# A change to a kernel

A Trainium2 kernel in raw Bass. Each change is traced through the code before it is run; then its result is given, and at the end why.

## The inputs

From the reference program:

~~~python
kernel_name = 'mk_gnn_preln_d4_gnn_r8_d6eeb2'
~~~

The reference program's inputs, by name, type and shape:

~~~text
x: float32 [1250, 512]
src: int32 [21250]
dst: int32 [21250]
edge_attr_128: float32 [21250, 128]
edge_weight: float32 [21250]
edge_weight1: float32 [21250, 1]
L0_gnn_W_self: float32 [512, 512]
L0_gnn_W_neigh: float32 [512, 512]
L0_gnn_bias: float32 [512]
L0_gnn_gamma: float32 [512]
L0_gnn_beta: float32 [512]
L1_gnn_W1: float32 [512, 256]
L1_gnn_b1: float32 [256]
L1_gnn_W2: float32 [256, 512]
L1_gnn_b2: float32 [512]
L2_gnn_W1: float32 [512, 640]
L2_gnn_b1: float32 [512]
L2_gnn_W2: float32 [512, 512]
L2_gnn_b2: float32 [512]
L2_gnn_W_ih: float32 [1536, 512]
L2_gnn_W_hh: float32 [1536, 512]
L2_gnn_b_ih: float32 [1536]
L2_gnn_b_hh: float32 [1536]
L2_gnn_gamma: float32 [512]
L2_gnn_beta: float32 [512]
L2_gnn_run_mean: float32 [512]
L2_gnn_run_var: float32 [512]
L3_gnn_W: float32 [512, 512]
L3_gnn_b: float32 [512]
~~~

## The kernel

This version passes the check below. Parts that the changes do not touch are left out, as marked.

~~~python
from contextlib import ExitStack
import numpy as np
import concourse.bass as bass
from concourse import mybir
F32 = mybir.dt.float32
I32 = mybir.dt.int32
F32R = mybir.dt.float32r
BF16 = mybir.dt.bfloat16
ALU = mybir.AluOpType
ACT = mybir.ActivationFunctionType
AX_X = mybir.AxisListType.X
P = 128
N = 1250
E = 21250
D = 512
DH = 256
DE = 128
# ... lines 18 to 22 left out
COL = 8
J = -(-(JV + 1) // COL) * COL
PAIR = 2 * P
CELLS = NT * NT
CELL_CHUNKS = (E + CELLS * (P - 1)) // P
CELL_CHUNKS = -(-CELL_CHUNKS // 8) * 8
DST_PAIRS = -(-((E + NT * (PAIR - 1)) // PAIR) // 4) * 4
DST_CHUNKS = 2 * DST_PAIRS
AW = CELLS * P
SPARE = 2
SPAN = 512 // (CELLS + 1)
SPANS = -(-J // SPAN)
EW = DE + 4
# ... lines 36 to 39 left out
GROUP = 8
WIDE = 2 * GROUP
SPLIT = 0
TURN = 8
EARLY = CELL_CHUNKS // TURN // COL
def at_least(eng, semaphore, value):
    if not isinstance(value, int) or value > 0:
        eng.wait_ge(semaphore, value)
def numbered(names):
    return {name: n for n, name in enumerate(names)}
def build_gnn(nc, x_in, src_in, dst_in, attr_in, w_in, w1_in, w_self, w_neigh, b0, gamma0, beta0,
              w1_1, b1_1, w2_1, b2_1, w1_2, b1_2, w2_2, b2_2, w_ih, w_hh, b_ih, b_hh,
              gamma2, beta2, mean2, var2, w_3, b_3, out):
    cell_rows = nc.dram_tensor("cell_rows", (P * (CELL_CHUNKS + SPARE), 4), F32, kind="Internal").ap()
# ... lines 54 to 67 left out
    with ExitStack() as ctx:
        def sb(name, shape, dt=F32):
            return ctx.enter_context(nc.sbuf_tensor(name, shape, dt))
        def sem(name):
            return ctx.enter_context(nc.semaphore(name))
# ... lines 73 to 89 left out
        erowT = sb_behind(low.shape[1] + 6 * KT * D + GROUP * (D + EW), "erowT", [P, 2, 4, P], F32R)
# ... lines 91 to 103 left out
        cellm = free[:, 0:CELL_CHUNKS * 4].rearrange("p (c w) -> p c w", c=CELL_CHUNKS)
# ... lines 105 to 110 left out
        ident = sb("ident", [P, P])
# ... lines 112 to 123 left out
        places_at = sb("places_at", [1, CELL_CHUNKS + DST_PAIRS], I32)
        cell_at = places_at[:, 0:CELL_CHUNKS]
        dst_at = places_at[:, CELL_CHUNKS:]
        gidx = sb("gidx", [P, 2 * SPAN], I32)
        cring = tiles[:, 3, 0:2 * SPAN * 4].rearrange("p (a c w) -> p a c w", a=2, c=SPAN)
        pb = [ctx.enter_context(nc.psum_tensor(f"pb{n}", [P, 512], F32)) for n in range(8)]
        adj3 = adj.rearrange("p (m c d) -> p m c d", m=2, c=CELLS)
        wst = g[:, 0:2 * KT * 640].rearrange("p (b k f) -> p b k f", b=2, k=KT)
        B1 = CELLS + 1
        B2 = NT + 1
        O_PARTS = [0, 9, 18, 27, SPANS]
        BATCHES = [0, 2, 6, 14, 24, SPANS]
# ... lines 136 to 172 left out
        before = temp(B1)
# ... lines 174 to 222 left out
        def edge_rows(k, n=1):
            bank = erow if k % WIDE < GROUP else erow_far
            return bank[:, k % GROUP:k % GROUP + n]
# ... lines 226 to 235 left out
        assert acur[0] <= 2 * CELLS * P
# ... lines 237 to 287 left out
        dst_hot, weighted = sem("dst_hot"), sem("weighted")
# ... lines 289 to 309 left out
        g_landed = [sem(f"g_landed{k}") for k in range(GROUP)]
        erow_landed = [sem(f"erow_landed{k}") for k in range(WIDE // 4)]
        turned, turned_read = sem("turned"), sem("turned_read")
        hot_distance = sem("hot_distance")
        edge_mm, msg_added, high_ready, msg_ready = sem("edge_mm"), sem("msg_added"), sem("high_ready"), sem("msg_ready")
        hot_ready, summed, sums_added = sem("hot_ready"), sem("summed"), sem("sums_added")
        gru_loaded = sem("gru_loaded")
        weight_high, weight_low = sem("weight_high"), sem("weight_low")
        p_high, p_low = sem("p_high"), sem("p_low")
        w3_high, w3_low, agg_low_ready = sem("w3_high"), sem("w3_low"), sem("agg_low_ready")
        part_turned, part_high, part_low = sem("part_turned"), sem("part_high"), sem("part_low")
        b1_loaded = sem("b1_loaded")
        w1e_loaded = sem("w1e_loaded")
        w1e_rounded, w1e_split = sem("w1e_rounded"), sem("w1e_split")
        row_split = sem("row_split")
        vec2_loaded = sem("vec2_loaded")
        gate_in, gate_out = sem("gate_in"), sem("gate_out")
        x_done = sem("x_done")
        stored = sem("stored")
        blocks = [("w1h", 0), ("hh0", 0), ("hh1", 1), ("hh2", 2), ("w3", 0), ("ih0", 0), ("ih1", 1), ("ih2", 2),
# ... lines 330 to 336 stand in the diff
        for n, (name, third) in enumerate(blocks):
            act_jobs += [("w", n, k) for k in range(5 if n == 0 else KT)]
            if name[0:2] == "ih":
                act_jobs += [("m", third, k) for k in range(KT)] + [("c", third)]
        for t in range(NT + 1):
            act_jobs += ([("hsT", t)] if t < NT else []) + ([("zs", t - 1)] if t else [])
        h1_jobs = ["deg0", "deg1", ("h1T", 0)]
        for t in range(NT):
            h1_jobs += ([("h1T", t + 1)] if t + 1 < NT else []) + [("g1", t)]
        act_jobs += h1_jobs + [("a1T", t) for t in range(NT)]
        act_jobs += [("h2T", t) for t in range(NT)]
        act_jobs += [("agg3T", t) for t in range(NT)]
        A = numbered(act_jobs)
        dve_jobs = ["before", "total"] + [("slot", g) for g in range(SPANS)] + ["prefix2", "tables"] + [("ys", t) for t in range(NT)]
        def sums_then(a, y):
            order = [(a, 0), (a, 1)]
            for t in range(NT):
                order += ([(a, t + 2)] if t + 2 < NT else []) + [(y, t)]
            return order
        dve_jobs += [("y0", t) for t in range(NT)]
        dve_jobs += [("x1", t) for t in range(NT)] + sums_then("a1", "y1")
        dve_jobs += [("p2", t) for t in range(NT)]
        for t in range(NT):
            dve_jobs += [("hn", t), ("r", t), ("z", t), ("in", t)]
        dve_jobs += sums_then("agg3", "y3")
        V = numbered(dve_jobs)
        root_jobs = [("he", t) for t in range(NT)]
        for t in range(NT):
            root_jobs += [("y0", t), ("h1", t)] + (["dinv"] if t == DINV_AFTER else [])
        root_jobs += [(kind, t) for t in range(NT) for kind in ("n1", "h2")] + ["bn"] + [("h3", t) for t in range(NT)]
        ROOT = numbered(root_jobs)
        FIRST_ROWS = [5, 6, 7, 8, 0, 1, 2, 3, 4]
        PARTS3 = numbered([("matrix", 0)] + [("row", k) for k in FIRST_ROWS] + [("matrix", 1), ("row", 9)]
                          + [("matrix", t) for t in range(2, NT)])
        wj = {b: A[("w", b, KT - 1 if b else 4)] + 1 for b in range(len(blocks))}
        raw_src = {"w1h": w1_2, "ih0": w_ih, "ih1": w_ih, "ih2": w_ih, "hh0": w_hh, "hh1": w_hh,
                   "hh2": w_hh, "w3": w_3, "self": w_self, "neigh": w_neigh}
        def act_bank(job):
            return pb[A[job] % 4]
        def dve_bank(job):
# ... lines 377 to 382 stand in the diff
        def store_weights(sp, n):
            sp.wait_ge(act_read, wj[n])
            if n == 0:
                sp.dma_start(w1e_dram, tiles[:, 0]).then_inc(wt_stored[0], 16)
            sp.dma_start(wt_dram[blocks[n][0]], ws[:, n % 2].rearrange("p k f -> p (k f)")).then_inc(wt_stored[n % 2], 16)
        @block.sync
        def _(sp):
            def column(dst, src1d, done):
                sp.dma_start(dst[:, 0:JV], src1d[0:JV * P].rearrange("(p j) -> p j", j=JV)).then_inc(done, 16)
                sp.dma_start(dst[0:REST, JV:JV + 1], src1d[JV * P:E].rearrange("(p j) -> p j", j=1)).then_inc(done, 16)
            sp.wait_ge(const_ready, 1)
            column(srci, src_in, ends_loaded)
            column(dsti, dst_in, ends_loaded)
            column(wt_t, w_in, edges_loaded)
            column(w1t_t, w1_in.rearrange("e a -> (e a)"), edges_loaded)
            sp.wait_ge(zero_ready, 1)
            zc = (CELL_CHUNKS + SPARE) * 4
            sp.dma_start(cell_rows.rearrange("(p c) w -> p (c w)", p=P), h.rearrange("p t d -> p (t d)")[:, 0:zc]).then_inc(cells_zeroed, 16)
            for k in range(KT):
                sp.dma_start(b2_col[:, k:k + 1], b2_2[k * P:(k + 1) * P].rearrange("(p a) -> p a", a=1)).then_inc(b2_loaded, 16)
# ... lines 403 to 407 left out
            for n, (name, third) in enumerate(blocks):
                if n >= 2:
                    sp.wait_ge(for_act, wj[n - 2])
                wide = DE + D if name == "w1h" else D
# ... lines 412 to 419 left out
                if n == len(blocks) - 1:
                    sp.wait_ge(b2_ready, 1)
                    for k, v in enumerate((b0, gamma0, beta0)):
                        sp.dma_start(vec[:, k], v.rearrange("(a f) -> a f", a=1).to_broadcast([P, D])).then_inc(vec_loaded, 16)
# ... lines 424 to 444 left out
            sp.dma_start(free[:, 0:CELL_CHUNKS * 4],
                         cell_rows.rearrange("(p c) w -> p (c w)", p=P)[:, 0:CELL_CHUNKS * 4]).then_inc(cells_loaded, 16)
            edge_v = attr_in[0:JV * P, :].rearrange("(p j) f -> p j f", j=JV)
            for q in range(2):
                sp.dma_start(ering[:, 4 * q:4 * q + 4, 0:DE], edge_v[:, 4 * q:4 * q + 4, :]).then_inc(e_loaded[q], 16)
# ... lines 450 to 457 left out
            turns = J // COL
            def edge_turn(i, last):
                for q in range(2):
                    for k in range(4 * q, 4 * q + 4):
                        sp.wait_ge(e_scattered[k], 16 * i)
                    if not last or q == 0:
                        sp.dma_start(ering[:, 4 * q:4 * q + 4, 0:DE],
                                     edge_v[:, bass.ds(COL * i + 4 * q, 4), :]).then_inc(e_loaded[q], 16)
                    else:
                        k = JV - COL * i
                        sp.dma_start(ering[:, 4:k, 0:DE], edge_v[:, COL * i + 4:JV, :]).then_inc(e_loaded[q], 16)
                        sp.dma_start(ering[0:REST, k, 0:DE], attr_in[JV * P:E, :]).then_inc(e_loaded[q], 16)
            for i in range(1, EARLY):
                edge_turn(i, False)
            sp.wait_ge(block_added, CELL_CHUNKS)
# ... lines 473 to 490 left out
            with sp.Fori(EARLY + 1, turns - 1) as i:
                edge_turn(i, False)
            edge_turn(turns - 1, True)
# ... lines 494 to 497 left out
            sp.dma_start(b1_v, b1_2.rearrange("(a f) -> a f", a=1).to_broadcast([P, D])).then_inc(b1_loaded, 16)
            for v, row in ((bx_v, b_ih[0:D]), (by_v, b_ih[D:2 * D]), (bz_v, b_ih[2 * D:3 * D]),
                           (bw_v, b_hh[2 * D:3 * D]), (sc_v, gamma2), (sh_v, beta2)):
                sp.dma_start(v, row.rearrange("(a f) -> a f", a=1).to_broadcast([P, D])).then_inc(vec2_loaded, 16)
            sp.dma_start(mean_v, mean2.rearrange("(a f) -> a f", a=1).to_broadcast([P, D])).then_inc(vec2_loaded, 16)
# ... lines 503 to 506 left out
            sp.dma_start(var_v, var2.rearrange("(a f) -> a f", a=1).to_broadcast([P, D])).then_inc(vec2_loaded, 16)
            sp.dma_start(vec[:, 0], b_hh[0:D].rearrange("(a f) -> a f", a=1).to_broadcast([P, D])).then_inc(vec2_loaded, 16)
            sp.dma_start(vec[:, 1], b_hh[D:2 * D].rearrange("(a f) -> a f", a=1).to_broadcast([P, D])).then_inc(vec2_loaded, 16)
            edge_t = dst_rows.rearrange("(p c) w -> p c w", p=P)
            def rows_turn(i, n=WIDE, between=None):
                for q in range(n // 4):
                    at_least(sp, turned, WIDE * i + 4 * q - 12)
                    sp.sem_inc(rows_passed, 1)
                    at_least(sp, msg_added, WIDE * i + 4 * q - 12)
                    sp.sem_inc(rows_passed, 1)
                    at_least(sp, hot_ready, WIDE * i + 4 * q - 12)
                    sp.sem_inc(rows_passed, 1)
                    sp.dma_start(edge_rows(4 * q, 4), edge_t[:, bass.ds(WIDE * i + 4 * q, 4), :]).then_inc(erow_landed[q], 16)
                    if between:
                        between(q)
            for t in range(NT):
                if t == NT // 2:
                    for k in range(COL):
                        sp.wait_ge(e_scattered[k], 16 * turns)
# ... lines 526 to 529 left out
            def gru_piece(n):
                c = bass.ds(GRU_PIECE * n, GRU_PIECE)
# ... lines 532 to 536 left out
            with sp.Fori(1, whole) as i:
# ... lines 538 to 540 left out
            sp.dma_start(vec[:, 2], b_3.rearrange("(a f) -> a f", a=1).to_broadcast([P, D])).then_inc(vec_loaded, 16)
# ... lines 542 to 557 left out
        def _(pool):
# ... lines 559 to 568 left out
            nc.gpsimd.memset(ident[:], 1.0).then_inc(const_ready, 1)
            nc.gpsimd.memset(tri, 1.0).then_inc(const_ready, 1)
            pool.wait_ge(const_ready, 3)
            nc.gpsimd.affine_select(out=ident[:], in_=ident[:], compare_op=ALU.is_equal, fill=0.0, base=0,
# ... lines 573 to 583 left out
            def index_span(i, a, n=SPAN):
                for k in range(n):
                    at_least(pool, c_scattered[a][k], 16 * i)
                passed()
                c = bass.ds(SPAN * (2 * i + a), n)
                nc.gpsimd.tensor_copy(cring[:, a, 0:n], pay1[:, c, :])
                nc.gpsimd.tensor_copy(gidx[:, SPAN * a:SPAN * a + n], idx1[:, c]).then_inc(cells_indexed, 1)
            def scatter_span(i, a, prepare_next, n=SPAN):
                pool.wait_ge(cells_indexed, 2 * i + a + 1)
                passed()
                for k in range(n):
                    nc.gpsimd.indirect_dma_start(cell_rows[:, :], bass.IndirectOffsetOnAxis(gidx[:, SPAN * a + k:SPAN * a + k + 1], 0),
# ... lines 596 to 599 left out
            for n in range(len(BATCHES) - 1):
                first, last = BATCHES[n] // 2, BATCHES[n + 1] // 2 - 1
# ... lines 602 to 605 left out
                if last > first:
                    with pool.Fori(first, last) as i:
                        scatter_span(i, 0, lambda: index_span(i, 1))
                        scatter_span(i, 1, lambda: index_span(i + 1, 0))
                scatter_span(last, 0, lambda: index_span(last, 1, rest if final else SPAN))
                scatter_span(last, 1, None, rest if final else SPAN)
# ... lines 612 to 614 left out
            turns = J // COL
            nc.gpsimd.memset(ering[:, :, DE + 2:EW], 0.0).then_inc(e_ready, 1)
            def prepare_edges(i, q):
                for k in range(4 * q, 4 * q + 4):
                    at_least(pool, e_scattered[k], 16 * i)
                passed()
                c = bass.ds(COL * i + 4 * q, 4)
                nc.gpsimd.tensor_copy(ering[:, 4 * q:4 * q + 4, DE:DE + 2], pay2[:, c, :]).then_inc(e_ready, 1)
                nc.gpsimd.tensor_copy(gidx[:, 4 * q:4 * q + 4], idx2[:, c]).then_inc(edges_indexed, 1)
            def edges_there(i, q, last=False):
                pool.wait_ge(e_loaded[q], 16 * i + (32 if last and q else 16))
# ... lines 626 to 630 left out
            def scatter_column(k):
                nc.gpsimd.indirect_dma_start(dst_rows[:, :], bass.IndirectOffsetOnAxis(gidx[:, k:k + 1], 0),
                                             ering[:, k, :], None).then_inc(e_scattered[k], 16)
            def weights_turn(i, with_column=None):
                for q in range(TURN // 2):
                    pool.wait_ge(dst_hot, TURN * i + 2 * q + 2)
                    hot = ohd(2 * q, 2)
                    nc.gpsimd.tensor_tensor(hot[:, :, 1:3], hot[:, :, 0:1].to_broadcast([P, 2, 2, P]),
                                            cellm[:, bass.ds(TURN * i + 2 * q, 2), 2:4].unsqueeze(3).to_broadcast([P, 2, 2, P]),
# ... lines 640 to 651 left out
            for i in range(COL * EARLY, CELL_CHUNKS // TURN):
                weights_turn(i)
            def scatter_edges(i, q, last=False):
                prepare_edges(i, q)
                edges_there(i, q, last)
                for k in range(4 * q, 4 * q + 4):
                    scatter_column(k)
            with pool.Fori(EARLY, turns - 1) as i:
                scatter_edges(i, 0)
                scatter_edges(i, 1)
            scatter_edges(turns - 1, 0)
            scatter_edges(turns - 1, 1, True)
# ... lines 664 to 667 left out
            def gather_turn(i, n=WIDE):
                for k in range(n):
# ... lines 670 to 672 left out
                    if k % 2 == 0:
                        at_least(pool, summed, WIDE * i + k - 6)
                        passed()
                    nc.gpsimd.indirect_dma_start(rows[:, k % GROUP, :], None, p_rows[:, :],
                                                 bass.IndirectOffsetOnAxis(edge_rows(k).bitcast(I32)[:, 0, DE:DE + 1], 0)
                                                 ).then_inc(g_landed[k % GROUP], 16)
            gather_turn(0)
            with pool.Fori(1, DST_CHUNKS // WIDE) as i:
# ... lines 681 to 683 left out
        def _(act):
            def copy_job(job, dst, src=None):
                act.wait_ge(for_act, A[job] + 1)
                b = act_bank(job)
                nc.scalar.copy(dst, b[:, 0:src] if src else b[:]).then_inc(act_read, 1)
# ... lines 689 to 692 left out
            nc.scalar.copy(pay1[:, :, 2], wt_t)
            nc.scalar.copy(pay1[:, :, 3], w1t_t).then_inc(weights_copied, 1)
# ... lines 695 to 716 left out
            def one_hot_sources():
                def turn(i):
                    for q in range(TURN // 2):
                        at_least(act, block_done, TURN * i + 2 * q - 6)
                        for k in (2 * q, 2 * q + 1):
                            ins = nc.scalar.activation(ohs[:, k], iota1[:], ACT.Abs,
                                                       bias=cellm[:, bass.ds(TURN * i + k, 1), 0:1].rearrange("p a w -> p (a w)"))
                        ins.then_inc(src_distance, 1)
                        act.wait_ge(src_distance, TURN // 2 * i + q + 1)
                        two = ohs[:, 2 * q:2 * q + 2].rearrange("p c s -> p (c s)")
                        nc.scalar.activation(two, two, ACT.Relu, bias=1.0, scale=-1.0).then_inc(src_hot, 1)
                turn(0)
                with act.Fori(1, CELL_CHUNKS // TURN) as i:
                    turn(i)
# ... lines 731 to 785 left out
            nc.scalar.dma_start(vec[:, 1], b2_1.rearrange("(a f) -> a f", a=1).to_broadcast([P, D])).then_inc(vec_loaded, 16)
# ... lines 787 to 790 left out
            nc.scalar.dma_start(vec[:, 0, 0:DH], b1_1.rearrange("(a f) -> a f", a=1).to_broadcast([P, DH])).then_inc(vec_loaded, 16)
# ... lines 792 to 796 left out
            for k in range(KT):
                nc.scalar.copy(w1h_high[:, k], ws[:, 0, k]).then_inc(p_high, 1)
            def h2_turned(t):
                act.wait_ge(for_dve, V[("p2", t - 2)] + 1)
                copy_job(("h2T", t), flat(h2T_high[:, t % 2]))
            turned1(0)
            for t in range(NT):
                if t + 1 < NT:
                    turned1(t + 1)
                if t == NT - 2:
                    act.wait_ge(for_dve, V[("a1", NT - 1)] + 1)
                    for k in range(2):
                        copy_job(("h2T", k), flat(h2T_high[:, k]))
                root(("n1", t), one_rstd[:])
                if t == NT - 1:
                    h2_turned(2)
                root(("h2", t), one_rstd[:])
            for t in range(3, NT):
                h2_turned(t)
                if t == BN_AFTER + 2:
                    act.wait_ge(w1e_loaded, 16)
                    nc.scalar.copy(w1e_high[:], w1e_sb).then_inc(w1e_rounded, 1)
                if t == BN_AFTER + 4:
                    root("bn", var_v)
# ... lines 821 to 827 stand in the diff
                row = rows[:, k % GROUP]
                nc.scalar.activation(high[:, k % 4] if k % 2 == SPLIT else row, row, ACT.Relu).then_inc(high_ready, 1)
            def hot(c, k):
                act.wait_ge(turned, c + 1)
                nc.scalar.activation(hot_far[:, k % 2], iota1[:], ACT.Abs, bias=edge_rows(k)[:, 0, DE + 1:DE + 2]).then_inc(hot_distance, 1)
                at_least(act, summed, c - 3)
                act.wait_ge(hot_distance, c + 1)
                nc.scalar.activation(hot_dst[:, k % 4], hot_far[:, k % 2], ACT.Relu, bias=1.0, scale=-1.0).then_inc(hot_ready, 1)
            for c in range(5):
                turned_copy(c, c)
            hot(0, 0)
            relu(0, 0)
            def turn(i, n, last):
                for k in range(n):
                    c = WIDE * i + k
                    if not last or k + 5 < n:
                        turned_copy(c + 5, k + 5)
                    if not last or k + 1 < n:
                        hot(c + 1, k + 1)
                        relu(c + 1, k + 1)
            turn(0, WIDE, False)
            with act.Fori(1, DST_CHUNKS // WIDE) as i:
                turn(i, WIDE, False)
            turn(DST_CHUNKS // WIDE, DST_CHUNKS % WIDE, True)
            def high_of_turned(kind, t):
                if t:
                    act.wait_ge(for_dve, V[("hn" if kind == "hgT" else "in", t - 1)] + 1)
                act.wait_ge(part_turned, 2 * t + (1 if kind == "hgT" else 2))
                nc.scalar.copy(high[:, 0 if kind == "hgT" else 2], part_bank(kind, t)[:]).then_inc(part_high, 1)
            def high_of_weights(b):
                for k in range(KT):
                    nc.scalar.copy(gru_high[b][k], gru_w[:, b, k]).then_inc(weight_high, 1)
            def high_matrix(t):
                act.wait_ge(adj3_loaded[t % 2], 16 * (t // 2 + 1))
                if t >= 2:
                    act.wait_ge(for_dve, V[("agg3", t - 2)] + 1)
                nc.scalar.copy(a3[:, t % 2, 0], adj_part3[:, t % 2]).then_inc(high3, 1)
            def high_rows(k):
                act.wait_ge(h_ready, 2 * NT + k + 1)
                nc.scalar.copy(h3[:, 0, k], h[:, k]).then_inc(high3, 1)
# ... lines 868 to 902 left out
            for k in range(KT):
                nc.scalar.copy(ws_high[:, 1, k], ws[:, 0, k]).then_inc(w3_high, 1)
# ... lines 905 to 910 left out
        def _(pe):
            def to_act(job):
                at_least(pe, act_read, A[job] - 3)
                return act_bank(job)
            def to_dve(job):
                at_least(pe, dve_read, V[job] - 3)
                return dve_bank(job)
            def turn_tile(job, tile):
                b = to_act(job)
                k = tile.shape[-1] // P
                for q in range(k):
                    ins = nc.tensor.transpose(b[:, q * P:(q + 1) * P], tile[:, q * P:(q + 1) * P], ident[:])
# ... lines 923 to 936 left out
            def turn_weights(n):
                pe.wait_ge(raw_loaded[n % 2], 16 * (n // 2 + 1))
                for k in range(5 if n == 0 else KT):
                    b = to_act(("w", n, k))
                    f = (k * P) % 640
                    for o in range(KT):
                        ins = nc.tensor.transpose(b[:, o * P:(o + 1) * P], wst[:, n % 2, o, f:f + P], ident[:])
# ... lines 944 to 954 left out
            def rank_span(g):
# ... lines 956 to 960 left out
                for part in (base_hi, base_lo):
                    ins = nc.tensor.matmul(b[:, 0:n * B1], row_of[:, g], part.unsqueeze(1).to_broadcast([P, n, B1]),
# ... lines 963 to 993 left out
            nc.tensor.matmul(b[0:1, 0:P], tabf[:, 0:1], ident[:], start=True, stop=True)
            nc.tensor.matmul(b[0:1, P:2 * P], tabf[:, 1:2], ident[:], start=True, stop=True)
            nc.tensor.matmul(b[0:1, 2 * P:3 * P], tabf[:, 2:3], ident[:], start=True, stop=True)
            nc.tensor.matmul(b[0:1, 3 * P:4 * P], tabf[:, 3:4], ident[:], start=True, stop=True).then_inc(for_dve, 1)
            def build_blocks():
                def turn(i):
                    for k in range(TURN):
                        at_least(pe, block_added, TURN * i + k - 3)
                        if k % 2 == 0:
                            pe.wait_ge(src_hot, TURN // 2 * i + k // 2 + 1)
                            pe.wait_ge(weighted, TURN // 2 * i + k // 2 + 1)
                        nc.tensor.matmul(pb[k % 4][:, 0:3 * P], ohs[:, k], ohd(k, 1).rearrange("p a m d -> p (a m d)"),
                                         start=True, stop=True).then_inc(block_done, 1)
                turn(0)
                with pe.Fori(1, CELL_CHUNKS // TURN) as i:
                    turn(i)
# ... lines 1010 to 1040 left out
            pe.wait_ge(block_added, CELL_CHUNKS)
# ... lines 1042 to 1084 left out
                if t == NT - 2:
                    for k in range(2):
                        pe.wait_ge(h_ready, NT + k + 1)
                        turn_tile(("h2T", k), h[:, k])
                pe.wait_ge(act_read, A[("a1T", t)] + 1)
                linear(("y1", t), [(a1T[:, t % 2], w2_sb)], D)
            def linear_parts(job, left_high, left_low, right_high, right_low):
                b = to_dve(job)
                for k in range(KT):
                    nc.tensor.matmul(b[:], left_high[:, k], right_high[:, k], start=k == 0, stop=False)
                    nc.tensor.matmul(b[:], left_high[:, k], right_low[:, k], start=False, stop=False)
                    ins = nc.tensor.matmul(b[:], left_low[:, k], right_high[:, k], start=False, stop=k == KT - 1)
                ins.then_inc(for_dve, 1)
            for t in range(NT):
                if 2 <= t + 1 < NT:
                    pe.wait_ge(h_ready, NT + t + 2)
                    turn_tile(("h2T", t + 1), h[:, t + 1])
                pe.wait_ge(p_low, KT + t + 1)
                linear_parts(("p2", t), h2T_high[:, t % 2], h2T_low[:, t % 2], w1h_high, w1h_low)
            pe.wait_ge(w1e_split, 1)
            pe.wait_ge(dve_read, V[("p2", NT - 1)] + 1)
# ... lines 1106 to 1113 stand in the diff
                at_least(pe, msg_added, c - 3)
                nc.tensor.matmul(e_bank(k)[:], erowT[:, 0, k % 4], w1e_high[:], start=True, stop=False)
                nc.tensor.matmul(e_bank(k)[:], erowT[:, 0, k % 4], w1e_low[:], start=False, stop=False)
                nc.tensor.matmul(e_bank(k)[:], erowT[:, 1, k % 4], w1e_high[:], start=False, stop=True).then_inc(edge_mm, 1)
            def s_edges(i, k):
                c = WIDE * i + k
                whole = k % 2 != SPLIT
                if whole:
                    pe.wait_ge(high_ready, c + 1)
                else:
                    pe.wait_ge(msg_ready, lows(WIDE) * i + lows(k + 1))
                pe.wait_ge(hot_ready, c + 1)
                if k % 2 == 0:
                    at_least(pe, sums_added, WIDE // 2 * i + k // 2 - 1)
                sums, hot = pb[4 + (k // 2) % 2][:], hot_dst[:, k % 4]
                if whole:
                    nc.tensor.matmul(sums, hot.bitcast(F32), rows[:, k % GROUP], start=k % 2 == 0, stop=k % 2 == 1).then_inc(summed, 1)
                else:
                    nc.tensor.matmul(sums, hot, high[:, k % 4], start=k % 2 == 0, stop=False)
                    nc.tensor.matmul(sums, hot, low_part[:, k % 4], start=False, stop=k % 2 == 1).then_inc(summed, 1)
            for k in range(5):
                t_edges(0, k)
            for k in range(3):
                m_edges(0, k)
            def turn(i, n, first, last):
                for k in range(n):
                    if not last or k + 5 < n:
                        t_edges(i + (k + 5) // WIDE, (k + 5) % WIDE)
                    if not last or k + 3 < n:
                        m_edges(i + (k + 3) // WIDE, (k + 3) % WIDE)
                    if not (first and k == 0):
                        s_edges(i if k else i - 1, (k - 1) % WIDE)
            turns = DST_CHUNKS // WIDE
            turn(0, WIDE, True, False)
            with pe.Fori(1, turns) as i:
                turn(i, WIDE, False, False)
            turn(turns, DST_CHUNKS % WIDE, False, True)
            s_edges(turns, DST_CHUNKS % WIDE - 1)
            pe.wait_ge(sums_added, DST_PAIRS)
            def blocks4(tile):
                return tile.rearrange("p (k n) -> p k n", k=KT)
            def turn_part(kind, t, tile):
                if t >= 2:
                    pe.wait_ge(part_low, 2 * (t - 2) + (1 if kind == "hgT" else 2))
                b = part_bank(kind, t)
                for q in range(KT):
                    ins = nc.tensor.transpose(b[:, q * P:(q + 1) * P], tile[:, q * P:(q + 1) * P], ident[:])
                ins.then_inc(part_turned, 1)
            def turns2(t):
                turn_part("hgT", t, h[:, t])
                turn_part("r2T", t, r2[:, t])
            hg_parts = blocks4(high[:, 0]), blocks4(high[:, 1])
            at_parts = blocks4(high[:, 2]), blocks4(high[:, 3])
            def three_products(t, job, parts, b, first, last):
                bank = to_dve((job, t)) if first else dve_bank((job, t))
                for k in range(KT):
# ... lines 1170 to 1174 left out
                    ins = nc.tensor.matmul(bank[:], parts[1][:, k], high_w, start=False, stop=last and k == KT - 1)
                if last:
# ... lines 1177 to 1189 left out
            def sum_rows3(t, rows_of, first, last):
                b = to_dve(("agg3", t)) if first else dve_bank(("agg3", t))
                pe.wait_ge(low3, PARTS3[("matrix", t)] + 1)
                for k in rows_of:
                    if t == 0:
                        pe.wait_ge(low3, PARTS3[("row", k)] + 1)
                    for left, right in ((0, 0), (0, 1), (1, 0)):
                        ins = nc.tensor.matmul(b[:], a3[:, t % 2, left, k], h3[:, right, k],
                                               start=first and k == rows_of[0] and left + right == 0,
                                               stop=last and k == rows_of[-1] and left == 1)
                if last:
# ... lines 1201 to 1221 left out
        def _(dve):
# ... lines 1223 to 1229 left out
            zc = (CELL_CHUNKS + SPARE) * 4
# ... lines 1231 to 1244 left out
            for q in range(len(O_PARTS) - 1):
                c = slice(SPAN * O_PARTS[q], min(SPAN * O_PARTS[q + 1], J))
                n = c.stop - c.start
                vtt(oh1[:, c], iob[:, 0:B1].unsqueeze(1).to_broadcast([P, n, B1]),
                    cell_b[:, c].unsqueeze(2).to_broadcast([P, n, B1]), ALU.is_equal).then_inc(hot1_ready, 1)
            vts(row_of, iob_f[:, 0:SPANS].unsqueeze(2).to_broadcast([P, SPANS, P]), pidx[:, 0:1], None, ALU.is_equal)
# ... lines 1251 to 1260 left out
            nc.vector.tensor_reduce(before, whole(dve_bank("before")), AX_X, ALU.add).then_inc(dve_read, 1)
# ... lines 1262 to 1269 left out
            link(vtt(offs, endp, nsup, ALU.subtract))
            link(nc.vector.memset(offs[:, B1 - 1:B1], float(CELL_CHUNKS)))
# ... lines 1272 to 1277 left out
            for n in range(len(BATCHES) - 1):
# ... lines 1279 to 1291 left out
                link(vstt(sum_a[:, c], sum_a[:, c], float(CELL_CHUNKS + SPARE), sum_b[:, c], ALU.mult, ALU.add))
                nc.vector.tensor_copy(idx1[:, c], sum_a[:, c]).then_inc(order_ready[0], 1)
            for col in range(3):
                link(vts(cmp_t[:, 0:CELLS], endp[:, 0:CELLS], pidx[:, col:col + 1], None, ALU.is_le))
                link(nc.vector.tensor_reduce(tabf[:, col:col + 1], cmp_t[:, 0:CELLS], AX_X, ALU.add))
            link(vts(tabf[:, 0:3], tabf[:, 0:3], float(CELLS - 1), float(P), ALU.min, ALU.mult))
            dve.wait_ge(b2_loaded, 16 * KT)
            nc.vector.tensor_copy(b2_wide, b2_col.unsqueeze(2).to_broadcast([P, KT, P])).then_inc(b2_ready, 1)
            nc.vector.tensor_copy(pay2[:].bitcast(I32)[:, :, 0], srci)
            link(vts(pay2[:, :, 1], dt_f, 1.0, -1.0, ALU.add, ALU.mult))
            def places(buckets, bucket_of, chunks, unit, job, idx, tab_cols, width, ready):
                ohb, csb = oh[:, 0:buckets], cs[:, 0:buckets]
                link(vtt(ohb, iob[:, 0:buckets].unsqueeze(2).to_broadcast([P, buckets, J]),
                         bucket_of.unsqueeze(1).to_broadcast([P, buckets, J]), ALU.is_equal))
# ... lines 1306 to 1310 left out
                vtt(ptot[:, 1:buckets], pcum[:, 1:buckets], pcum[:, 0:buckets - 1],
                    ALU.subtract).then_inc(totals_ready, 1)
# ... lines 1313 to 1320 left out
                link(vtt(offs[:, 0:buckets], endp[:, 0:buckets], nsup[:, 0:buckets], ALU.subtract))
# ... lines 1322 to 1324 left out
                link(vtt(offs[:, 0:buckets], offs[:, 0:buckets], pcum[:, 0:buckets], ALU.subtract))
# ... lines 1326 to 1354 left out
            def layernorm(job, dst, src):
# ... lines 1356 to 1358 left out
                link(vts(dst, src, one_mv[:, 0:1], one_rstd[:], ALU.subtract, ALU.mult))
# ... lines 1360 to 1374 left out
            link(nc.vector.tensor_copy(cell_at, b[0:1, 0:CELL_CHUNKS]))
# ... lines 1376 to 1379 left out
                dve.wait_ge(wt_stored[k], 16 * (4 - 2 * k))
            for t in range(NT):
                if t + 2 < NT:
                    norm0(t + 2)
                if t >= 2:
                    dve.wait_ge(ye_stored[t % 2], 16 * (t // 2))
                read(("ys", t), lambda b: vtt(ye[:, t % 2], b[:], vec[:, 0], ALU.add))
                if t == 0:
                    dve.wait_ge(m_stored, 16 * 6)
                    dve.wait_ge(cells_zeroed, 16)
                    dve.wait_ge(zeroed, 16 * 6)
                nc.vector.memset(xs[:, t], 0.0)
                nc.vector.memset(h[:, t], 0.0)
                if t < NT // 2:
                    nc.vector.memset(g[:, t * D:(t + 1) * D], 0.0)
            dve.wait_ge(for_act, A[("hsT", NT - 1)] + 1)
            for k in range(4):
                dve.wait_ge(he_stored[k], 16 * ((NT + 3 - k) // 4))
            for k in range(2):
                dve.wait_ge(ye_stored[k], 16 * (NT // 2))
# ... lines 1400 to 1434 stand in the diff
                    for n, part in enumerate(group):
                        blocks_of = adj3[:, m, part.start * NT:part.stop * NT].rearrange("p (t s) d -> p t s d", s=NT)
                        total = deg_parts[:, m, part]
                        if s > 1:
                            dve.wait_ge(step, chain[0] - len(group) + 1)
                        chain[0] += 1
                        ins = vtt(total, blocks_of[:, :, 0] if s == 1 else total, blocks_of[:, :, s], ALU.add)
                        ins.then_inc(step, 1)
                dve.wait_ge(step, chain[0])
            halves = [slice(0, NT // 2), slice(NT // 2, NT)]
            degree(0, halves)
            dve.sem_inc(deg_ready, 1)
            dve.wait_ge(adj3_stored[0], 16)
            nc.vector.memset(xs[:, NT - 1], 0.0).then_inc(x_free, 1)
            degree(1, halves)
            dve.sem_inc(deg_ready, 1)
            dve.wait_ge(act_read, A["deg0"] + 1)
            link(vts(invc[:], deg[:, 0:NT], 1.0, None, ALU.max))
            link(nc.vector.reciprocal(invc[:], invc[:]))
            for t in range(NT):
# ... lines 1455 to 1462 left out
                link(vstt(y, y, one_mv[:, 0:1], vec[:, 1], ALU.subtract, ALU.mult))
# ... lines 1464 to 1491 left out
            for k in range(KT):
                dve.wait_ge(p_high, k + 1)
                vtt(w1h_low[:, k], ws[:, 0, k], w1h_high[:, k].bitcast(F32), ALU.subtract).then_inc(p_low, 1)
            def low_h2(t):
                dve.wait_ge(act_read, A[("h2T", t)] + 1)
                vtt(h2T_low[:, t % 2], act_bank(("h2T", t))[:].rearrange("p (k n) -> p k n", k=KT),
                    h2T_high[:, t % 2].bitcast(F32), ALU.subtract).then_inc(p_low, 1)
# ... lines 1499 to 1516 left out
            for t in range(NT):
                if t + 3 < NT:
                    low_h2(t + 3)
                if t >= 2:
                    dve.wait_ge(p_stored[t % 2], 16 * (t // 2))
                read(("p2", t), lambda b: vtt(tiles[:, 2 + t % 2], b[:], b1_v, ALU.add))
                if t == BN_AFTER:
                    dve.wait_ge(vec2_loaded, 16 * 13)
                    vts(var_v, var_v, BN_EPS, None, ALU.add).then_inc(square_ready, 1)
                if t == BN_AFTER + 3:
                    dve.wait_ge(edges_indexed, 2 * (J // COL))
                    dve.wait_ge(w1e_rounded, 1)
                    vtt(w1e_low[:], w1e_sb, w1e_high[:].bitcast(F32), ALU.subtract).then_inc(w1e_split, 1)
                if t == BN_AFTER + 2:
                    link(vtt(bx_v, bx_v, vec[:, 0], ALU.add))
                    link(vtt(by_v, by_v, vec[:, 1], ALU.add))
            dve.wait_ge(root_ready, ROOT["bn"] + 1)
            link(nc.vector.reciprocal(var_v, var_v))
            link(vtt(sc_v, sc_v, var_v, ALU.mult))
            link(vtt(mean_v, mean_v, sc_v, ALU.mult))
            link(vtt(sh_v, sh_v, mean_v, ALU.subtract))
            link(vts(one_more, sc_v, 1.0, None, ALU.add))
            dve.sem_inc(vec_folded, 1)
# ... lines 1540 to 1546 stand in the diff
                row = rows[:, k % GROUP]
                vtt(row, e_bank(k)[:], row, ALU.add).then_inc(msg_added, 1)
            def low(i, k):
                if k % 2 != SPLIT:
                    return
                dve.wait_ge(high_ready, WIDE * i + k + 1)
                vstt(low_part[:, k % 4], rows[:, k % GROUP], 0.0, high[:, k % 4].bitcast(F32), ALU.max, ALU.subtract).then_inc(msg_ready, 1)
            def add_sums(i, q):
                n = WIDE // 2 * i + q
                at = table_values(dst_at[0:1, bass.ds(n, 1)], (NT - 1) * D)[0]
                dve.wait_ge(summed, 2 * n + 2)
                at_least(dve, sums_added, n)
                tile = g[:, bass.ds(at, D)]
                vtt(tile, pb[4 + q % 2][:], tile, ALU.add).then_inc(sums_added, 1)
            def turn(i, n, first, last):
                pairs = WIDE // 2
                for k in range(n):
                    if not last or k + 4 < n:
                        low_row(i + (k + 4) // WIDE, (k + 4) % WIDE)
                    if not last or k + 2 < n:
                        message(i + (k + 2) // WIDE, (k + 2) % WIDE)
                    if not last or k + 1 < n:
                        low(i + (k + 1) // WIDE, (k + 1) % WIDE)
                    if k % 2 == 1 and not (first and k == 1):
                        add_sums(i if k > 1 else i - 1, (k // 2 - 1) % pairs)
                if last:
                    add_sums(i, n // 2 - 1)
            turns = DST_CHUNKS // WIDE
            dve.wait_ge(w1e_split, 1)
            for k in range(4):
                low_row(0, k)
            message(0, 0)
            message(0, 1)
            low(0, 0)
            turn(0, WIDE, True, False)
            with dve.Fori(1, turns) as i:
                turn(i, WIDE, False, False)
            turn(turns, DST_CHUNKS % WIDE, False, True)
            def low_of_turned(kind, t):
                n = 0 if kind == "hgT" else 1
                dve.wait_ge(part_high, 2 * t + n + 1)
                vtt(high[:, 2 * n + 1], part_bank(kind, t)[:], high[:, 2 * n].bitcast(F32), ALU.subtract).then_inc(part_low, 1)
            def low_of_weights(b):
                for k in range(KT):
                    dve.wait_ge(weight_high, KT * b + k + 1)
                    vtt(gru_low[b][:, k], gru_w[:, b, k], gru_high[b][k].bitcast(F32), ALU.subtract).then_inc(weight_low, 1)
            low_of_turned("hgT", 0)
            low_of_weights(0)
            low_of_turned("r2T", 0)
            for b in range(1, 6):
                low_of_weights(b)
            def low_matrix(t):
                dve.wait_ge(high3, PARTS3[("matrix", t)] + 1)
                vtt(a3[:, t % 2, 1], adj_part3[:, t % 2], a3[:, t % 2, 0].bitcast(F32), ALU.subtract).then_inc(low3, 1)
            def low_rows(k):
                dve.wait_ge(high3, PARTS3[("row", k)] + 1)
                vtt(h3[:, 1, k], h[:, k], h3[:, 0, k].bitcast(F32), ALU.subtract).then_inc(low3, 1)
            for t in range(NT):
# ... lines 1605 to 1635 left out
                link(vtt(n, n, h[:, t], ALU.subtract))
# ... lines 1637 to 1650 left out
            def low_agg(t):
                dve.wait_ge(act_read, A[("agg3T", t)] + 1)
                vtt(agg_low[:, t % 2], act_bank(("agg3T", t))[:].rearrange("p (k n) -> p k n", k=KT),
                    hT_high[:, t % 2].bitcast(F32), ALU.subtract).then_inc(agg_low_ready, 1)
            sum3(0)
            low_matrix(2)
            for k in range(KT):
                dve.wait_ge(w3_high, k + 1)
                vtt(ws_high[:, 0, k], ws[:, 0, k], ws_high[:, 1, k].bitcast(F32), ALU.subtract).then_inc(w3_low, 1)
# ... lines 1660 to 1689 left out
~~~

## The check

Each version is built for the chip and then run in the instruction-level simulator with its race detector on. The run must end, and the outputs must be finite and agree with the reference within bounds. A version can fail by a data race, a semaphore race, a deadlock, NaN or inf, wrong values, a read of memory that it has not written, or a refusal by the build. The simulator fills memory that was never written with NaN and refuses most reads of bytes that still belong to an earlier tile.

## Change 1, to the kernel above

~~~diff
--- before.py
+++ after.py
@@ -330,7 +330,6 @@
                   ("neigh", 0), ("self", 0)]
         PREFIX2_AFTER = 5
         DINV_AFTER = 1
-        READ = 4 * TURN
         BN_AFTER = 4
         BEHIND = 3
         act_jobs = []
@@ -377,6 +376,8 @@
             return pb[4 + V[job] % 4]
         def part_bank(kind, t):
             return pb[(0 if kind == "hgT" else 2) + t % 2]
+        def turned_slot(k):
+            return pb[k % 2][:, k // 2 % 4 * P:(k // 2 % 4 + 1) * P]
         def e_bank(k):
             return pb[(2, 3, 6, 7)[k % 4]]
         block = ctx.enter_context(nc.Block())
@@ -821,7 +822,7 @@
             def turned_copy(c, k):
                 act.wait_ge(turned, c + 1)
                 at_least(act, edge_mm, c - 3)
-                nc.scalar.copy(erowT[:, 0, k % 4], pb[k % 2][:, 0:P]).then_inc(turned_read, 1)
+                nc.scalar.copy(erowT[:, 0, k % 4], turned_slot(k)).then_inc(turned_read, 1)
             def relu(c, k):
                 act.wait_ge(msg_added, c + 1)
                 at_least(act, summed, c - 3)
@@ -1106,8 +1107,8 @@
             def t_edges(i, k):
                 c = WIDE * i + k
                 pe.wait_ge(erow_landed[k // 4], 16 * i + 16)
-                at_least(pe, row_split, c - 1)
-                nc.tensor.transpose(pb[k % 2][:, 0:P], edge_rows(k)[:, 0, 0:DE], ident[:]).then_inc(turned, 1)
+                at_least(pe, row_split, c - 7)
+                nc.tensor.transpose(turned_slot(k), edge_rows(k)[:, 0, 0:DE], ident[:]).then_inc(turned, 1)
             def m_edges(i, k):
                 c = WIDE * i + k
                 pe.wait_ge(row_split, c + 1)
@@ -1400,35 +1401,35 @@
             link(nc.vector.memset(adj[:, 0:6 * D], 0.0))
             def hot(i, k):
                 vtt(ohd(k % TURN, 1)[:, :, 0], counting.unsqueeze(1),
-                    cellm[:, bass.ds(READ * i + k, 1), 1:2].to_broadcast([P, 1, P]), ALU.is_equal).then_inc(dst_hot, 1)
+                    cellm[:, bass.ds(2 * TURN * i + k, 1), 1:2].to_broadcast([P, 1, P]), ALU.is_equal).then_inc(dst_hot, 1)
             def table_values(table, last):
                 _, values = nc.values_load_multi_w_load_instructions(
                     table, engines=[mybir.EngineType.DVE], min_val=0, max_val=last,
                     skip_runtime_bounds_check_because="the table's entries are counts, cut to the last place by a minimum")
                 return values
             def add_block(i, k, at):
-                n = READ * i + k
+                n = 2 * TURN * i + k
                 dve.wait_ge(block_done, n + 1)
                 at_least(dve, block_added, n)
                 cell = matrices[:, :, bass.ds(at, P)]
                 vtt(cell, pb[k % 4][:, 0:3 * P].rearrange("p (m d) -> p m d", m=3), cell, ALU.add).then_inc(block_added, 1)
-            def turn(i, n):
-                at = table_values(cell_at[0:1, bass.ds(READ * i, n)], (CELLS - 1) * P)
-                for k in range(n):
+            def turn(i, last):
+                at = table_values(cell_at[0:1, bass.ds(2 * TURN * i, 2 * TURN)], (CELLS - 1) * P)
+                for k in range(2 * TURN):
                     add_block(i, k, at[k])
-                    if n == READ or k + TURN < n:
+                    if not last or k < TURN:
                         hot(i, k + TURN)
             counting = pb[4][:, 0:P]
             link(nc.vector.tensor_copy(counting, iota1[:]))
             dve.wait_ge(cells_loaded, 16)
             dve.wait_ge(wt_stored[0], 32)
-            turns = CELL_CHUNKS // READ
+            turns = CELL_CHUNKS // (2 * TURN)
             for k in range(TURN):
                 hot(0, k)
-            turn(0, READ)
-            with dve.Fori(1, turns) as i:
-                turn(i, READ)
-            turn(turns, CELL_CHUNKS % READ)
+            turn(0, False)
+            with dve.Fori(1, turns - 1) as i:
+                turn(i, False)
+            turn(turns - 1, True)
             dve.wait_ge(block_added, CELL_CHUNKS)
             def degree(m, group):
                 for s in range(1, NT):
@@ -1540,7 +1541,7 @@
             dve.wait_ge(sums_clear, 1)
             def low_row(i, k):
                 dve.wait_ge(turned_read, WIDE * i + k + 1)
-                vtt(erowT[:, 1, k % 4], pb[k % 2][:, 0:P], erowT[:, 0, k % 4].bitcast(F32), ALU.subtract).then_inc(row_split, 1)
+                vtt(erowT[:, 1, k % 4], turned_slot(k), erowT[:, 0, k % 4].bitcast(F32), ALU.subtract).then_inc(row_split, 1)
             def message(i, k):
                 dve.wait_ge(edge_mm, WIDE * i + k + 1)
                 dve.wait_ge(g_landed[k % GROUP], 16 * (2 * i + k // GROUP) + 16)
~~~

### Trace

1. Diff, in order.
 - Constants: `READ = 4 * TURN` goes.
 - Helpers: `turned_slot(k)` gives a 128-column quarter of pb0 or pb1.
 - ScalarE `turned_copy`: reads `turned_slot(k)` instead of `pb[k % 2][:, 0:P]`.
 - TensorE `t_edges`: writes `turned_slot(k)`, and its wait on `row_split` falls from c-1 to c-7.
 - VectorE block adding: stride 32 becomes 2 * TURN = 16, in `hot`, `add_block`, `turn`, `cell_at` and the loop bounds. It touches ohd, pb0-3, `dst_hot`, `block_done` and `block_added`.
 - VectorE `low_row`: reads `turned_slot(k)` and increments `row_split`.

2. Does the new block loop cover every chunk? NT = 10 for N = 1250, so CELLS = 100. `CELL_CHUNKS` starts as (21250 + 12700) // 128 = 265 and is rounded to 272. 272 / 16 = 17 exactly, so `turns` = 17. The trips are turn(0), Fori 1..15 and turn(16, True). `add_block` runs n = 0..15, 16..255 and 256..271. That is 272 adds, matching `dve.wait_ge(block_added, CELL_CHUNKS)`.

3. Does `hot` run the right number of times? The prologue gives 0..7. Turn 0 gives 8..23, turn 15 gives 248..263, and the last turn with `k < TURN` gives 264..271. In total 8 + 16*16 + 8 = 272. The ohd slot is (k+8) % 8 = k % 8, and hot(c+8) follows add_block(c), which waited `block_done` at c+1, so TensorE has finished with that slot. The Pool write of planes 1:3 precedes that matmul through `weighted`. The `cell_at` read spans 16i..16i+15 and ends at 271, inside the 272 entries. It loads 16 values a turn where 32 were loaded before. Nothing breaks here.

4. PSUM banks of the block loop: n % 4 equals k % 4 since 16 is a multiple of 4, matching the PE side's `pb[k % 4]` with TURN = 8. `counting` is in pb4 and PE writes only pb0-3 there. This part is closed.

5. `turned_slot` values: k=0 is pb0 0:128, k=1 is pb1 0:128, k=2 is pb0 128:256, k=3 is pb1 128:256, k=4 and 5 are columns 256:384, k=6 and 7 are columns 384:512, and k=8 is back to pb0 0:128. WIDE = 16 is a multiple of 8, so the pattern also holds across turns. All three users name the same helper with the same k. Shape is [128,128] fp32, legal for a transpose output and for both readers. The name is defined before the engine bodies.

6. Are bytes reused too early? Transpose c reuses the slot of c-8. The wait `at_least(pe, row_split, c - 7)` means rows 0..c-8 are split. `low_row(c-8)` waits `turned_read` at c-7, so the ScalarE copy is done too. For c=8 the wait is 1, so row 0 is split. The bytes are safe.

7. Is the erowT ring still ordered? `turned_copy(c)` waits `edge_mm` at c-3, so m_edges(c-4) is done, which itself needed `row_split` at c-3. That covers the DVE read of erowT[:, 0] and the PE reads of both halves. `low_row(c)` follows `turned_copy(c)` through `turned_read`. No dependence on the changed wait.

8. Can a transpose in one quarter spoil another quarter's data? By the Trainium skill's PSUM page, a first_mm write clears bits over the bank but not data, and nothing here accumulates in pb0 or pb1. The values stay.

9. Does anything now separate TensorE from the readers at the level of a bank? The same page states that two different engines on one bank and quadrant at once collide, disjoint columns included, and that guarding must be by bank. Before the change, c waited `row_split` at c-1, meaning row c-2, the last user of the same bank, had been read by both engines. Now trace the first trips: `for k in range(5): t_edges(0, k)` has waits of -7..-3, all skipped by `at_least`. Rows 0..3 share erow_landed[0], so one landing frees four transposes. t(0) writes pb0 and raises `turned` to 1. ScalarE then starts `turned_copy(0, 0)`, reading pb0 0:128. TensorE goes on to t(1) in pb1 and t(2) in pb0 128:256 with no wait on `turned_read` or `row_split`. Both span all four quadrants. So a ScalarE read and a TensorE write of pb0 are unordered.

10. Does program order on PE close it in a middle trip? At trip k the order is t(c+5), m(c+3), s(c-1). Before t(c'), the last m is m(c'-3), which waited `row_split` at c'-2, so rows up to c'-3 are split. Row c'-2, in the same bank as c', is not covered. For c' = 21 the new direct wait is 14, and m(18) gives 19 (rows 0..18). Row 19 sits in pb1 like row 21 and may still be being read by `turned_copy` or `low_row`. The s_edges waits concern older rows. The gap exists in every trip, and in the prologue also for t(4) against rows 0 and 2.

11. Last trip: DST_CHUNKS = 184 = 11*16 + 8. The final t_edges is k=7, c=183, waiting 176; m(180) gives row_split 181, leaving row 181 uncovered in pb1. No count is unreachable, since 184 splits occur, so no deadlock. `turned` and `row_split` each keep a single incrementing engine, so no semaphore race.

12. Do later pb0/pb1 users meet leftovers? `turn_part` follows `sums_added` at DST_PAIRS, by which time all rows have been copied and split. Closed.

13. Weighing: the block loop is arithmetically sound, and the slot bytes are protected by c-7. The remaining fault is TensorE writing pb0 or pb1 while ScalarE or VectorE reads another quarter of the same bank, unordered from the very first transposes and likely overlapping in time, since t(2) needs nothing after t(0) has released the copy. The values would be right if only bytes mattered, so the expected failure is a PSUM bank conflict reported as a race.

Verdict before the run: it fails with a data race (chance of passing: 14 in 100).

### Result

The version failed with a data race.

~~~text
PsumBankConflict: PSUM bank conflict (core 0): Activation READ(pb0) and the earlier PE WRITE(pb0) both use PSUM bank 0, partitions 0-31, and nothing orders them: the earlier instruction is PE instruction #1531 and engine Activation is only synchronized with PE instructions through #1527.
Prior Instruction I-4921 :  PE Matmult wait:S[erow_landed1]>=16 out=[dt.float32@pb0_set+256:[[512, 128], [1, 128]]] in=[dt.float32@ident_set:[[128, 128], [1, 128]], dt.float32@arena_set+19472:[[40960, 128], [1, 128]]] start_tensor_calc=True stop_tensor_calc=True is_transpose=True tile_size=(128, 128) tile_position=(0, 0)  update:S[turned]++1
Current Instruction I-2521 : ACT TensorCopy wait:S[turned]>=1 out=[dt.float32r@erowT_set:[[1024, 128], [1, 128]]] in=[dt.float32@pb0_set:[[512, 128], [1, 128]]]  update:S[turned_read]++1
~~~

## Why change 1 failed

Another version passed the same check. Against the failing version (the hunks that bear on the fault; 3 others are left out):

~~~diff
--- before.py
+++ after.py
@@ -376,8 +376,6 @@
             return pb[4 + V[job] % 4]
         def part_bank(kind, t):
             return pb[(0 if kind == "hgT" else 2) + t % 2]
-        def turned_slot(k):
-            return pb[k % 2][:, k // 2 % 4 * P:(k // 2 % 4 + 1) * P]
         def e_bank(k):
             return pb[(2, 3, 6, 7)[k % 4]]
         block = ctx.enter_context(nc.Block())
@@ -820,9 +818,9 @@
                 if t == BN_AFTER + 4:
                     root("bn", var_v)
             def turned_copy(c, k):
-                act.wait_ge(turned, c + 1)
-                at_least(act, edge_mm, c - 3)
-                nc.scalar.copy(erowT[:, 0, k % 4], turned_slot(k)).then_inc(turned_read, 1)
+                act.wait_ge(turned, c + 2)
+                at_least(act, edge_mm, c - 2)
+                nc.scalar.copy(erowT[:, 0, k % 4:k % 4 + 2].rearrange("p c f -> p (c f)"), pb[k // 2 % 2][:, 0:2 * P]).then_inc(turned_read, 1)
             def relu(c, k):
                 act.wait_ge(msg_added, c + 1)
                 at_least(act, summed, c - 3)
@@ -1105,13 +1103,13 @@
             pe.wait_ge(w1e_split, 1)
             pe.wait_ge(dve_read, V[("p2", NT - 1)] + 1)
             def t_edges(i, k):
-                c = WIDE * i + k
                 pe.wait_ge(erow_landed[k // 4], 16 * i + 16)
-                at_least(pe, row_split, c - 7)
-                nc.tensor.transpose(turned_slot(k), edge_rows(k)[:, 0, 0:DE], ident[:]).then_inc(turned, 1)
+                at_least(pe, row_split, WIDE // 2 * i + k // 2 - 1)
+                for c in range(2):
+                    nc.tensor.transpose(pb[k // 2 % 2][:, c * P:(c + 1) * P], edge_rows(k + c)[:, 0, 0:DE], ident[:]).then_inc(turned, 1)
             def m_edges(i, k):
                 c = WIDE * i + k
-                pe.wait_ge(row_split, c + 1)
+                pe.wait_ge(row_split, WIDE // 2 * i + k // 2 + 1)
                 at_least(pe, msg_added, c - 3)
                 nc.tensor.matmul(e_bank(k)[:], erowT[:, 0, k % 4], w1e_high[:], start=True, stop=False)
                 nc.tensor.matmul(e_bank(k)[:], erowT[:, 0, k % 4], w1e_low[:], start=False, stop=False)
@@ -1132,14 +1130,14 @@
                 else:
                     nc.tensor.matmul(sums, hot, high[:, k % 4], start=k % 2 == 0, stop=False)
                     nc.tensor.matmul(sums, hot, low_part[:, k % 4], start=False, stop=k % 2 == 1).then_inc(summed, 1)
-            for k in range(5):
+            for k in range(0, 6, 2):
                 t_edges(0, k)
             for k in range(3):
                 m_edges(0, k)
             def turn(i, n, first, last):
                 for k in range(n):
-                    if not last or k + 5 < n:
-                        t_edges(i + (k + 5) // WIDE, (k + 5) % WIDE)
+                    if k % 2 == 0 and (not last or k + 6 < n):
+                        t_edges(i + (k + 6) // WIDE, (k + 6) % WIDE)
                     if not last or k + 3 < n:
                         m_edges(i + (k + 3) // WIDE, (k + 3) % WIDE)
                     if not (first and k == 0):
@@ -1540,8 +1538,9 @@
             dve.sem_inc(vec_folded, 1)
             dve.wait_ge(sums_clear, 1)
             def low_row(i, k):
-                dve.wait_ge(turned_read, WIDE * i + k + 1)
-                vtt(erowT[:, 1, k % 4], turned_slot(k), erowT[:, 0, k % 4].bitcast(F32), ALU.subtract).then_inc(row_split, 1)
+                dve.wait_ge(turned_read, WIDE // 2 * i + k // 2 + 1)
+                vtt(erowT[:, 1, k % 4:k % 4 + 2].rearrange("p c f -> p (c f)"), pb[k // 2 % 2][:, 0:2 * P],
+                    erowT[:, 0, k % 4:k % 4 + 2].bitcast(F32).rearrange("p c f -> p (c f)"), ALU.subtract).then_inc(row_split, 1)
             def message(i, k):
                 dve.wait_ge(edge_mm, WIDE * i + k + 1)
                 dve.wait_ge(g_landed[k % GROUP], 16 * (2 * i + k // GROUP) + 16)
~~~

The fault is in `t_edges`. The wait `at_least(pe, row_split, c - 7)` protects only the bytes that `turned_slot(k)` reuses, eight rows back. Slots of even k all lie in pb0 and those of odd k in pb1.

In the prologue the waits for c = 0 to 4 are -7 to -3, so `at_least` emits none. Transpose 0 raises `turned` to 1 and frees `turned_copy(0, 0)`, which reads pb0 columns 0 to 127. TensorE goes on to k = 4, which writes `pb0_set+256` after waiting only for `erow_landed1`. The message names this pair: PE #1531, with Activation synchronized only through #1527. From the code, k = 2 is just as unordered against that read (not named). The old wait, `c - 1`, made row c - 2, the bank's last user, split first.

The repair puts each pair of transposes in one bank, `pb[k // 2 % 2]`. The copy waits `turned` at c + 2. The next use of the bank waits `WIDE // 2 * i + k // 2 - 1`, so pair p - 2 has been copied and split. That orders the accesses, a cure.

The bank rule comes from the message and from the Trainium skill's PSUM page. That page says such an overlap raises `PSUM_COLLISION` even at disjoint columns, with status 1004 and mostly wrong read data, so a chip would be harmed if the accesses overlap in time (not run).

The trace in hindsight. The forecast was right. Step 9 decided it, by asking about the bank after step 6 had closed the bytes; it named k = 2, while the message reports k = 4, which step 10 also lists against rows 0 and 2. Recounted: 272 block adds, 184 rows, and a `row_split` cover of 19 before row 21 with row 19 open, all hold. Step 3 leans on left-out lines for the increments of `weighted`, and step 2 takes NT = 10 although its definition is left out. The result settles the doubt about disjoint columns in one bank.

To carry over. When a change packs several PSUM slots into one bank and loosens the producer's wait to the slot's reuse distance, check that the wait still covers every reader on another engine of any slot in that bank.
